# A change to a kernel

A Trainium2 kernel in raw Bass. Each change is traced through the code before it is run; then its result is given, and at the end why.

## The inputs

The reference program's inputs, by name, type and shape:

~~~text
r_dense_t: float32 [512, 256]
ids: int32 [512, 26]
tbl_0: float32 [1000, 64]
tbl_1: float32 [125000, 64]
tbl_2: float32 [1000, 64]
tbl_3: float32 [12500, 64]
tbl_4: float32 [12500, 64]
tbl_5: float32 [12500, 64]
tbl_6: float32 [1000, 64]
tbl_7: float32 [12500, 64]
tbl_8: float32 [1000, 64]
tbl_9: float32 [1250, 64]
tbl_10: float32 [125000, 64]
tbl_11: float32 [1250, 64]
tbl_12: float32 [1250, 64]
tbl_13: float32 [1000, 64]
tbl_14: float32 [1000, 64]
tbl_15: float32 [1250, 64]
tbl_16: float32 [1000, 64]
tbl_17: float32 [1250, 64]
tbl_18: float32 [125000, 64]
tbl_19: float32 [1000, 64]
tbl_20: float32 [1250, 64]
tbl_21: float32 [1000, 64]
tbl_22: float32 [12500, 64]
tbl_23: float32 [1000, 64]
tbl_24: float32 [1000, 64]
tbl_25: float32 [1000, 64]
W_top1: float32 [768, 512]
b_top1: float32 [512]
W_top2: float32 [512, 256]
b_top2: float32 [256]
W_top3: float32 [256, 1]
L0_rec_Wd: float32 [128, 256]
L0_rec_gd: float32 [128]
L0_rec_bd: float32 [128]
L0_rec_Ws: float32 [128, 64]
L0_rec_gs: float32 [128]
L0_rec_bs: float32 [128]
L0_rec_Wsi: float32 [32, 26]
L0_rec_gsi: float32 [32]
L0_rec_bsi: float32 [32]
L0_rec_Wl: float32 [512, 528]
L0_rec_gl: float32 [512]
L0_rec_bl: float32 [512]
~~~

## The kernel

This version passes the check below. Parts that the changes do not touch are left out, as marked.

~~~python
from contextlib import ExitStack
import numpy as np
import concourse.bass as bass
from concourse import mybir
ALU = mybir.AluOpType
ACT = mybir.ActivationFunctionType
AX = mybir.AxisListType
F32 = mybir.dt.float32
I32 = mybir.dt.int32
P = 128
VOCAB = [1000, 125000, 1000, 12500, 12500, 12500, 1000, 12500, 1000, 1250, 125000, 1250, 1250, 1000,
         1000, 1250, 1000, 1250, 125000, 1000, 1250, 1000, 12500, 1000, 1000, 1000]
NF = len(VOCAB)
D = 64
EW = 128
PR = 32
B = 512
CHUNKS = B // P
HALF = P // 2
TILES = HALF * NF // P
QUARTERS = 4
QB = HALF // QUARTERS
SLOTS = CHUNKS * QUARTERS
SPAN = 6
MAXD = 512
USED = 384
DENSE = 256
H1 = 512
H2 = 256
BANDS = 4
BAND = PR // BANDS
MOMENTS = PR + 2
KU = USED // P
KD = DENSE // P
EPS = 1e-5
def pair_pieces():
    pieces, at = [], 0
    for band in (0, 1, 3, 2):
        pair, end = BAND * BAND * band, PR * BAND
        while pair < end:
            number = min(end - pair, P - at % P)
            pieces.append((at // P, at % P, band, pair, number))
            at, pair = at + number, pair + number
    assert at % P == 0
    return pieces
PIECES = pair_pieces()
KZ = PIECES[-1][0] + 1
MOVES = 16 * (len(PIECES) + 1)
LAST_BY_SP = [piece for piece in PIECES if piece[0] % 2 == 0]
LAST_BY_ACT = [piece for piece in PIECES if piece[0] % 2 == 1]
def first_sample(t):
    return P * t // NF
def tiles_of(q):
    end = [-(-(q1 + 1) * QB * NF // P) for q1 in range(QUARTERS)]
    begin = end[q - 1] if q else 0
    return begin, end[q] - begin
def mix_parts(q):
    parts = []
    for t in range(TILES):
        lo = max(q * QB, first_sample(t))
        hi = min((q + 1) * QB, (P * (t + 1) - 1) // NF + 1)
        if lo < hi:
            parts.append((t, lo - first_sample(t), lo - q * QB, hi - lo))
    return parts
PACK = {}
# ... lines 66 to 69 left out
PACKED = max(end for _, end in PACK.values())
PAIR_PACK = {}
# ... lines 72 to 75 left out
PAIR_COLUMNS = max(end for _, end in PAIR_PACK.values())
def tower(nc, table, ids, offs, small, row_w, owner, dense_t, wd_t, pairs, wl, w1, w2, z_dram, s_dram, out):
    with ExitStack() as ctx:
        def sb(name, shape, dt=F32):
            return ctx.enter_context(nc.sbuf_tensor(name, shape, dt))
        def psum(name, shape):
            return ctx.enter_context(nc.psum_tensor(name, shape, F32))
        def sem(name):
            return ctx.enter_context(nc.semaphore(name))
        turn_ps = psum("turn_ps", [P, 512])
        quad_ps = psum("quad_ps", [P, 512])
        mix_ps = psum("mix_ps", [P, 512])
        dots_ps = psum("dots_ps", [P, 512])
        proj_ps = psum("proj_ps", [P, 2, 512])
        o_ps = psum("o_ps", [P, 512])
        o_turn_ps = psum("o_turn_ps", [P, 512])
        dense_ps = [o_ps[:], o_turn_ps[:], o_ps[:], o_turn_ps[:]]
        x_ps = dots_ps
        xsum_ps = dots_ps
        moment_ps = o_ps[0:MOMENTS, :]
        h1_ps = [quad_ps[:], mix_ps[:], turn_ps[:], proj_ps[:, 0, :]]
        h2_ps = [dots_ps[:], proj_ps[:, 1, :]]
        h2_last_ps = o_turn_ps
        h1_early_ps = o_turn_ps
        y_ps = dots_ps[0:1, P * (CHUNKS - 1):P * CHUNKS]
        y_early_ps = turn_ps[0:1, :]
        ids_sb = sb("ids_sb", [P, CHUNKS * TILES * 2], I32)
        offs_sb = sb("offs_sb", [P, CHUNKS * TILES * 2], I32)
        rows_sb = sb("rows_sb", [P, CHUNKS * TILES * 2], I32)
        e_rows = sb("e_rows", [P, CHUNKS, TILES, 2 * D])
        e_unit = sb("e_unit", [P, TILES, 2 * D])
        e_cols = sb("e_cols", [P, 2, 4 * P])
        e_prod = sb("e_prod", [P, 4 * 2, D])
        var_n = sb("var_n", [P, 8])
        std_n = sb("std_n", [P, 8])
# ... lines 111 to 118 left out
        moments = sb("moments", [MOMENTS, CHUNKS, 4, PR])
        z_pairs = sb("z_pairs", [P, KZ, 4, PR])
        moment_cols = sb("moment_cols", [MOMENTS, P])
        z_last = sb("z_last", [P, KZ, 4, PR])
        moment_last = sb("moment_last", [MOMENTS, P])
        small_sb = sb("small_sb", [P, PACKED])
# ... lines 125 to 169 left out
        h1_dense = sb("h1_dense", [P, H1 // P, B])
# ... lines 171 to 182 left out
        mixed, f_ready, projected, sq_ready, ssq_ready, stdp_ready = (
            sem(n) for n in ("mixed", "f_ready", "projected", "sq_ready", "ssq_ready", "stdp_ready"))
        y_ready, x_placed, dotted, z_saved, z_moved = (
            sem(n) for n in ("y_ready", "x_placed", "dotted", "z_saved", "z_moved"))
# ... lines 187 to 198 left out
        h1_done, h1_ready, h2_done, h2_ready, top_done, y_done = (
            sem(n) for n in ("h1_done", "h1_ready", "h2_done", "h2_ready", "top_done", "y_done"))
        early_done, early_added, top_early_done, y_early_done = (
            sem(n) for n in ("early_done", "early_added", "top_early_done", "y_early_done"))
        block = ctx.enter_context(nc.Block())
        def place(s):
            return s // QUARTERS, s % QUARTERS
        def wait(eng, semaphore, count):
            if not isinstance(count, int) or count > 0:
                eng.wait_ge(semaphore, count)
        def is_last(chunk):
            return isinstance(chunk, int) and chunk == CHUNKS - 1
        def o_turned_to(chunk, j):
            if is_last(chunk) and j == KU - 1:
                return h1_ps[H1 // P - 1][:, 0:P]
            return o_turn_ps[:, P * j:P * (j + 1)]
        def read_piece(eng, chunk, pairs_on_rows, piece, semaphore):
            t, row, band, pair, number = piece
            eng.dma_start(pairs_on_rows[row:row + number, t, :, :],
                          z_dram[chunk, band, :, :].rearrange("(k p) (c g) -> (p c) k g", k=4, g=PR)[pair:pair + number, :, :]
                          ).then_inc(semaphore, 16)
        def read_moments(eng, chunk, semaphore):
            eng.dma_start(moments[0:PR, chunk, :, :], s_dram[chunk, :, :].rearrange("(k p) g -> p k g", k=4)
                          ).then_inc(semaphore, 16)
        @block.sync
        def _(sp):
# ... lines 225 to 240 left out
            def write_z(chunk):
                sp.wait_ge(z_saved, chunk * QUARTERS + QUARTERS)
                mine = z_mine[:, bass.ds(chunk, 1), :, :]
                sp.dma_start(z_dram[bass.ds(chunk, 1), :, :, :].rearrange("s b p n -> p (s b) n"),
                             mine[:, :, 1:PR + 1, :].rearrange("p s (b c) g -> p (s b) (c g)", b=BANDS)).then_inc(z_out, 16)
                sp.dma_start(s_dram[bass.ds(chunk, 1), :, :].rearrange("s p g -> p (s g)"),
                             mine[:, :, 0, :].rearrange("p s g -> p (s g)")).then_inc(z_out, 16)
                sp.wait_ge(z_out, chunk * 32 + 32)
            def read_z(chunk):
                for piece in PIECES:
                    read_piece(sp, chunk, z_pairs, piece, z_moved)
                read_moments(sp, chunk, z_moved)
# ... lines 253 to 259 left out
            last = CHUNKS - 1
            sp.wait_ge(z_saved, SLOTS)
            sp.dma_start(z_dram[last, :, :, :].rearrange("b p n -> p b n"),
                         z_mine[:, last, 1:PR + 1, :].rearrange("p (b c) g -> p b (c g)", b=BANDS)).then_inc(z_last_out, 16)
# ... lines 264 to 267 left out
            read_moments(sp, last, s_last_in)
            sp.wait_ge(y_early_done, 1)
            sp.wait_ge(y_done, 1)
            sp.dma_start(out, y_out[:]).then_inc(out_done, 16)
            sp.wait_ge(out_done, 16)
        @block.gpsimd
        def _(pool):
            pool.memset(ones[:], 1.0).then_inc(consts, 1)
            pool.memset(eps[:], EPS).then_inc(consts, 1)
            pool.memset(gram[:], 0.0).then_inc(consts, 1)
            pool.memset(proj_w[:], 0.0).then_inc(consts, 1)
            pool.memset(feats[:, :, :, 0], 1.0).then_inc(consts, 1)
            pool.wait_ge(rows_ready, 1)
            def after_round(i):
                if i >= 1:
                    pool.wait_ge(dotted, i)
                elif i == 0:
                    pool.wait_ge(mixed, 1)
            for chunk in range(CHUNKS):
                for q in range(QUARTERS):
                    after_round(chunk * QUARTERS + q - 2)
                    t0, nt = tiles_of(q)
                    for t in range(t0, t0 + nt):
                        for ab in range(2):
                            col = (chunk * TILES + t) * 2 + ab
                            pool.indirect_dma_start(
                                out=e_rows[:, chunk, t, D * ab:D * (ab + 1)], out_offset=None, in_=table,
                                in_offset=bass.IndirectOffsetOnAxis(ap=rows_sb[:, col:col + 1], axis=0),
                            ).then_inc(gathered[chunk][q], 16)
        @block.tensor
        def _(pe):
# ... lines 299 to 301 left out
            pe.matmul(quad_ps[:, 0:PR], ones[0:NF, :], wsi_c[:], start=True, stop=True).then_inc(prep_pe, 1)
            pe.transpose(turn_ps[:, 0:D], ws_c[:], eye_sb[0:D, 0:D]).then_inc(prep_pe, 1)
            pe.wait_ge(prep_act, 2)
            pe.matmul(mix_ps[:, 0:D], ws_rows[:].rearrange("p a d -> p (a d)"), ws_rows[:, 0, :], start=True,
# ... lines 306 to 313 left out
            def top_dense(j):
                if j >= 2:
                    pe.wait_ge(dense_saved, j - 1)
                for c in range(KD):
                    mm = pe.matmul(dense_ps[j], w1_sb[:, KU + c, P * j:P * (j + 1)], dense_sb[:, c, :],
                                   start=(c == 0), stop=(c == KD - 1))
                mm.then_inc(dense_done, 1)
            pe.wait_ge(w1_dense_in, 16)
            top_dense(0)
            pe.wait_ge(prep_act, 6)
            pe.matmul(proj_ps[:, 1, :], ones[:], x_sq[:], start=True, stop=True).then_inc(prep_pe, 1)
            def sum_x():
                pe.wait_ge(x_ready, 1)
                pe.matmul(xsum_ps[:], ones[:], x_sb[:], start=True, stop=True).then_inc(xsum_done, 1)
            def weigh_moments(first, number):
                pe.wait_ge(wl_in, 16 * 3)
                pe.wait_ge(pick_ready, 1)
                pe.wait_ge(dense_saved, H1 // P)
                for c in range(first, first + number):
                    mm = pe.matmul(moment_ps, pick[:, c, :], wl_sb[:, c, :], start=(c == 0), stop=(c == KZ - 1))
                if first + number == KZ:
                    mm.then_inc(moment_done, 1)
            def turn(s):
                chunk, q = place(s)
                t0, nt = tiles_of(q)
                pe.wait_ge(gathered[chunk][q], 32 * nt)
                wait(pe, cols_ready, s)
                for t in range(nt):
                    mm = pe.transpose(turn_ps[:, P * t:P * (t + 1)], e_rows[:, chunk, t0 + t, :], eye_sb)
                mm.then_inc(turned, 1)
            def mix(s):
                _, q = place(s)
                pe.wait_ge(unit_ready, s + 1)
                wait(pe, f_ready, 2 * s)
                for n, (t, lo, at, number) in enumerate(mix_parts(q)):
                    mm = pe.matmul(mix_ps[:, PR * at:PR * (at + number)], e_unit[:, t, :],
                                   mixw_sb[:, t, lo:lo + number, :].rearrange("k b p -> k (b p)"),
                                   start=(n == 0), stop=(n == len(mix_parts(q)) - 1), skip_group_check=True)
                mm.then_inc(mixed, 1)
            def quad(s):
                _, q = place(s)
                _, nt = tiles_of(q)
                pe.wait_ge(cols_ready, s + 1)
                wait(pe, var_ready, s)
                for t in range(nt):
                    mm = pe.matmul(quad_ps[:, P * t:P * (t + 1)], e_cols[:, q % 2, P * t:P * (t + 1)], gram[:],
                                   start=True, stop=True)
                mm.then_inc(quad_done, 1)
            def dots(s):
                _, q = place(s)
                if s == 0:
                    pe.wait_ge(xsum_saved, 1)
                pe.wait_ge(y_ready, 2 * s + 2)
                pe.wait_ge(x_placed, s + 1)
                wait(pe, z_saved, s)
                for g in range(2 * QB // 4):
                    for k in range(4):
                        f = feats[:, q % 2, 4 * g + k, :]
                        mm = pe.matmul(dots_ps[PR * k:PR * (k + 1), (PR + 1) * g:(PR + 1) * (g + 1)], f[:, 2:PR + 2],
                                       f[:, 0:PR + 1], start=True, stop=True)
                mm.then_inc(dotted, 1)
            def project(s, ab):
                _, q = place(s)
                wait(pe, y_ready, 2 * s - 1 + ab)
                pe.wait_ge(f_ready, 2 * s + ab + 1)
                pe.matmul(proj_ps[:, ab, :], proj_w[:], f_sb[:, q % 2, ab, :], start=True,
                          stop=True).then_inc(projected, 1)
            def linear(chunk, part=range(KZ + 1)):
                pe.wait_ge(wl_ready, KZ)
                pe.wait_ge(moment_ready, 1)
                wait(pe, o_scaled, chunk)
                if not is_last(chunk):
                    pe.wait_ge(z_moved, chunk * MOVES + MOVES)
                pairs_on_rows, moments_on_rows = (z_last, moment_last) if is_last(chunk) else (z_pairs, moment_cols)
                for c in part:
                    if is_last(chunk) and c < KZ:
                        pe.wait_ge(z_last_in[c], 16 * sum(piece[0] == c for piece in PIECES))
                    if c < KZ:
                        pe.matmul(o_ps[:], pairs_on_rows[:, c, :, :].rearrange("p k g -> p (k g)"), wl_sb[:, c, :],
                                  start=(c == 0), stop=False)
                    else:
                        pe.wait_ge(moments_ready, chunk + 1)
                        pe.matmul(o_ps[:], moments_on_rows[:], moment_w[:], start=False, stop=True).then_inc(o_done, 1)
            def turn_o(chunk):
                pe.wait_ge(o_scaled, chunk + 1)
                wait(pe, o_saved, chunk)
                if chunk == 1:
                    pe.wait_ge(early_added, 2)
                if chunk == 2:
                    pe.wait_ge(early_added, 3)
                if is_last(chunk):
                    pe.wait_ge(h1_summed, H1 // P)
                for j in range(KU):
                    mm = pe.transpose(o_turned_to(chunk, j), o_unit[:, P * j:P * (j + 1)], eye_sb)
                mm.then_inc(o_turned, 1)
            def top_1(j, first, number):
                for c in range(KU):
                    mm = pe.matmul(h1_ps[j][:, P * first:P * (first + number)], w1_sb[:, c, P * j:P * (j + 1)],
                                   o_sb[:, c, P * first:P * (first + number)], start=(c == 0), stop=(c == KU - 1))
                return mm
            def top_early(chunk, j):
                pe.wait_ge(w1_in, 16)
                pe.wait_ge(o_saved, chunk + 1)
                for c in range(KU):
                    mm = pe.matmul(h1_early_ps[:, P * j:P * (j + 1)], w1_sb[:, c, P * j:P * (j + 1)],
                                   o_sb[:, c, P * chunk:P * (chunk + 1)], start=(c == 0), stop=(c == KU - 1))
                return mm
            for i in range(SLOTS - 1):
                turn(i)
                if i >= 1:
                    project(i - 1, 0)
                quad(i)
                if i >= 1:
                    project(i - 1, 1)
                if i in (6, 10, 14):
                    linear(i // 4 - 1, range(0, 2))
                if i in (7, 11):
                    linear(i // 4 - 1, range(3, 5))
                if i in (8, 12):
                    turn_o(i // 4 - 2)
                if i in (9, 13):
                    top_early(i // 4 - 2, 0)
                    top_early(i // 4 - 2, 1)
                mix(i)
                if i == 1:
                    sum_x()
                if i < 3:
                    top_dense(i + 1)
                if i == 3:
                    weigh_moments(0, 3)
                if i == 4:
                    weigh_moments(3, KZ - 3)
                if i in (6, 10, 14):
                    linear(i // 4 - 1, range(2, 3))
                if i in (7, 11):
                    linear(i // 4 - 1, range(5, KZ + 1))
                if i in (9, 13):
                    top_early(i // 4 - 2, 2).then_inc(early_done, 1)
                if i == 10:
                    top_early(0, 3).then_inc(early_done, 1)
                if i == SLOTS - 2:
                    project(i, 0)
                    project(i, 1)
                if i >= 1:
                    dots(i - 1)
            last = SLOTS - 1
            turn(last)
            linear(CHUNKS - 2, range(3, 4))
            quad(last)
            linear(CHUNKS - 2, range(4, KZ + 1))
            dots(last - 1)
            mix(last)
            project(last, 0)
            project(last, 1)
            pe.wait_ge(w1_in, 16)
            pe.wait_ge(var_ready, SLOTS)
            pe.wait_ge(cols_ready, SLOTS)
            turn_o(CHUNKS - 2)
            pe.wait_ge(o_saved, CHUNKS - 1)
            pe.wait_ge(f_ready, 2 * SLOTS)
            for j in range(2):
                top_1(j, CHUNKS - 2, 1).then_inc(h1_done, 1)
            dots(last)
            top_1(2, CHUNKS - 2, 1).then_inc(h1_done, 1)
            top_1(3, 1, CHUNKS - 2).then_inc(h1_done, 1)
            def top_2(first, number, turn, part=range(H1 // P)):
                for c in part:
                    pe.wait_ge(h1_ready, H1 // P * turn + c + 1)
                    for j in range(H2 // P):
                        to = (h2_last_ps[:, P * j:P * (j + 1)] if turn else h2_ps[j][:, P * first:P * (first + number)])
                        mm = pe.matmul(to, w2_sb[:, c, P * j:P * (j + 1)],
                                       h1_sb[:, c, P * first:P * (first + number)],
                                       start=(c == 0 and not (turn and j)),
                                       stop=(c == H1 // P - 1), skip_group_check=True)
                        if c == H1 // P - 1:
                            mm.then_inc(h2_done, 1)
            def top_3(first, number, turn):
                pe.wait_ge(h2_ready, H2 // P * (turn + 1))
                for c in range(H2 // P):
                    mm = pe.matmul(y_ps if turn else y_early_ps[:, P * first:P * (first + number)], w3_sb[:, c:c + 1],
                                   h2_sb[:, c, P * first:P * (first + number)], start=(c == 0), stop=(c == H2 // P - 1))
                return mm
            pe.wait_ge(w2_in, 16)
            pe.wait_ge(z_saved, SLOTS)
            top_2(0, CHUNKS - 1, 0)
            linear(CHUNKS - 1)
            top_3(0, CHUNKS - 1, 0).then_inc(top_early_done, 1)
            turn_o(CHUNKS - 1)
            pe.wait_ge(o_saved, CHUNKS)
            pe.wait_ge(o_saved_dve, 1)
            for j in range(H1 // P):
                if j == 2:
                    pe.wait_ge(y_early_done, 1)
                top_1(j, CHUNKS - 1, 1).then_inc(h1_done, 1)
            top_2(CHUNKS - 1, 1, 1)
            top_3(CHUNKS - 1, 1, 1).then_inc(top_done, 1)
        @block.scalar
        def _(act):
            act.wait_ge(consts, 5)
            act.activation(x_std[:, 0:1], eps[:, 0:1], ACT.Sqrt)
            act.wait_ge(small_in, 16)
            act.wait_ge(prep_pe, 1)
            for half in range(2):
                for ab in range(2):
# ... lines 518 to 520 left out
            act.wait_ge(prep_pe, 2)
            act.copy(ws_rows[:], turn_ps[:, 0:D].unsqueeze(1).to_broadcast([P, 2, D])).then_inc(prep_act, 1)
            act.activation(ws_grows[:], turn_ps[:, 0:D], ACT.Copy, scale=gs_sb[:, 0:1]).then_inc(prep_act, 1)
            act.wait_ge(prep_pe, 3)
            act.copy(gram[0:D, 0:D], mix_ps[0:D, 0:D])
# ... lines 526 to 531 left out
            act.wait_ge(prep_pe, 6)
            act.activation(x_std[:], proj_ps[:, 1, :], ACT.Sqrt, bias=eps[:, 0:1], scale=1.0 / EW).then_inc(prep_act, 1)
            def save_dense(j):
                act.wait_ge(dense_done, j + 1)
                act.copy(h1_dense[:, j, :], dense_ps[j]).then_inc(dense_saved, 1)
            save_dense(0)
            def square(s, ab):
                wait(act, ssq_ready, 2 * (s - 1) + ab + 1)
                act.wait_ge(projected, 2 * s + ab + 1)
                act.activation(y_sq[:, QB * ab:QB * (ab + 1), :].rearrange("p b q -> p (b q)"),
                               proj_ps[:, ab, :], ACT.Square).then_inc(sq_ready, 1)
            def save_cols(s):
                _, q = place(s)
                _, nt = tiles_of(q)
                act.wait_ge(turned, s + 1)
                wait(act, quad_done, s - 1)
                act.copy(e_cols[:, q % 2, 0:P * nt], turn_ps[:, 0:P * nt]).then_inc(cols_ready, 1)
            def save_f(s):
                _, q = place(s)
                act.wait_ge(mixed, s + 1)
                wait(act, projected, 2 * s - 2)
                for ab in range(2):
                    act.copy(f_sb[0:D, q % 2, ab, :], mix_ps[D * ab:D * (ab + 1), :]).then_inc(f_ready, 1)
            def root_n(s):
                act.wait_ge(var_ready, s + 1)
                act.activation(std_n[:], var_n[:], ACT.Sqrt, bias=eps[:, 0:1], scale=1.0 / EW).then_inc(std_ready, 1)
            def root_p(s):
                act.wait_ge(ssq_ready, 2 * s + 2)
                act.activation(std_p[:], var_p[:], ACT.Sqrt, bias=eps[:, 0:1], scale=1.0 / PR).then_inc(stdp_ready, 1)
            def place_x(s):
                chunk, q = place(s)
                act.wait_ge(x_ready, 1)
                wait(act, dotted, s - 1)
                x = x_sb[:].rearrange("p (s k q a i) -> p s k q a i", s=CHUNKS, k=4, q=QUARTERS, a=2)
                for ab in range(2):
                    src = x[:, bass.ds(chunk, 1), :, q, ab, :].rearrange("p s k i -> p (s i) k")
                    last = act.copy(feats[:, q % 2, QB * ab:QB * (ab + 1), 1].rearrange("p (i k) -> p i k", k=4), src)
                last.then_inc(x_placed, 1)
            def save_z(s):
                chunk, q = place(s)
                act.wait_ge(dotted, s + 1)
                n = 2 * QB // 4
                act.copy(z_mine[:, bass.ds(chunk, 1), :, n * q:n * (q + 1)].rearrange("p s c g -> p (s c) g"),
                         dots_ps[:, 0:(PR + 1) * n].rearrange("p (g c) -> p c g", c=PR + 1)).then_inc(z_saved, 1)
            def save_xsum():
                act.wait_ge(xsum_done, 1)
                act.copy(moments[PR:PR + 1, :, :, :].rearrange("p s k g -> p (s k g)"),
                         xsum_ps[PR:PR + 1, :]).then_inc(xsum_saved, 1)
            def save_moment_w():
                act.wait_ge(moment_done, 1)
                act.activation(moment_w[:], moment_ps, ACT.Copy, scale=gsi_m[0:MOMENTS, :]).then_inc(moment_saved, 1)
            def gain_wl(first, number):
                act.wait_ge(wl_mean_ready, 1)
                act.wait_ge(moment_done, 1)
                for c in range(first, first + number):
                    act.activation(wl_sb[:, c, :], wl_sb[:, c, :], ACT.Identity, bias=wl_bias[:, c:c + 1],
                                   scale=wl_gain[:, c:c + 1]).then_inc(wl_ready, 1)
            def take_moments(chunk):
                if is_last(chunk):
                    act.wait_ge(s_last_in, 16)
                else:
                    act.wait_ge(z_moved, chunk * MOVES + MOVES)
                    wait(act, o_done, chunk)
                act.copy((moment_last if is_last(chunk) else moment_cols)[:],
                         moments[:, chunk, :, :].rearrange("p k g -> p (k g)")).then_inc(moments_ready, 1)
            def square_o(chunk):
                act.wait_ge(o_done, chunk + 1)
                act.activation(o_sq[:], o_ps[:], ACT.Square, accum_out=o_var[:]).then_inc(osq_done, 1)
            def root_o(chunk):
                act.wait_ge(osq_done, chunk + 1)
                act.activation(o_std[:], o_var[:], ACT.Sqrt, bias=eps[:, 0:1], scale=1.0 / MAXD).then_inc(ostd_done, 1)
            def scale_o(chunk):
                act.wait_ge(orstd_done, chunk + 1)
                act.activation(o_unit[:], o_ps[:, 0:USED], ACT.Copy, scale=o_rstd[:, 0:1]).then_inc(o_scaled, 1)
            def save_o(chunk):
                act.wait_ge(o_turned, chunk + 1)
                for j in range(KU - 1 if is_last(chunk) else KU):
                    last_copy = act.activation(o_sb[:, j, P * chunk:P * (chunk + 1)], o_turned_to(chunk, j),
                                               ACT.Identity, bias=bl_sb[:, j:j + 1], scale=gl_sb[:, j:j + 1])
                last_copy.then_inc(o_saved, 1)
            def end_round(i):
                square(i, 1)
                place_x(i)
                root_p(i)
            for i in range(SLOTS - 1):
                save_cols(i)
                if i >= 1:
                    square(i - 1, 0)
                root_n(i)
                if i >= 1:
                    end_round(i - 1)
                save_f(i)
                if i == 1:
                    save_xsum()
                if i < 3:
                    save_dense(i + 1)
                if i == 4:
                    save_moment_w()
                if i == 5:
                    gain_wl(0, KZ)
                if i in (6, 10, 14):
                    take_moments((i - 6) // 4)
                if i in (7, 11):
                    square_o(i // 4 - 1)
                    root_o(i // 4 - 1)
                    scale_o(i // 4 - 1)
                if i in (8, 12):
                    save_o(i // 4 - 2)
                if i == SLOTS - 2:
                    square(i, 0)
                    end_round(i)
                if i >= 1:
                    save_z(i - 1)
            last = SLOTS - 1
            save_cols(last)
            root_n(last)
            place_x(last)
            square_o(CHUNKS - 2)
            root_o(CHUNKS - 2)
            save_f(last)
            save_z(last - 1)
            square(last, 0)
            square(last, 1)
            root_p(last)
            save_o(CHUNKS - 2)
            save_z(last)
            act.wait_ge(z_saved, SLOTS)
            act.dma_start(s_dram[CHUNKS - 1, :, :], z_mine[:, CHUNKS - 1, 0, :]).then_inc(s_last_out, 16)
            def relu_1(j, first, number, turn):
                act.wait_ge(early_added, 3)
                act.wait_ge(h1_summed, H1 // P * turn + j + 1)
                at = slice(P * first, P * (first + number))
                act.activation(h1_sb[:, j, at], h1_dense[:, j, at], ACT.Relu,
                               bias=b1_sb[:, j:j + 1]).then_inc(h1_ready, 1)
            def relu_2(j, first, number, turn):
                act.wait_ge(h2_done, H2 // P * 2 if turn else j + 1)
                at = slice(P * first, P * (first + number))
                act.activation(h2_sb[:, j, at], h2_last_ps[:, P * j:P * (j + 1)] if turn else h2_ps[j][:, at], ACT.Relu,
                               bias=b2_sb[:, j:j + 1]).then_inc(h2_ready, 1)
            for j in range(3):
                relu_1(j, 0, CHUNKS - 1, 0)
            act.wait_ge(z_last_out, 16)
            for piece in LAST_BY_ACT:
                read_piece(act, CHUNKS - 1, z_last, piece, z_last_in[piece[0]])
            relu_1(3, 0, CHUNKS - 1, 0)
            relu_2(0, 0, CHUNKS - 1, 0)
            take_moments(CHUNKS - 1)
            square_o(CHUNKS - 1)
            root_o(CHUNKS - 1)
            scale_o(CHUNKS - 1)
            save_o(CHUNKS - 1)
            for j in range(H1 // P):
                relu_1(j, CHUNKS - 1, 1, 1)
            for j in range(H2 // P):
                relu_2(j, CHUNKS - 1, 1, 1)
            act.wait_ge(top_done, 1)
            act.copy(y_out[:, P * (CHUNKS - 1):B], y_ps).then_inc(y_done, 1)
        @block.vector
        def _(dve):
            links = [0]
            def link(instruction):
                links[0] += 1
                instruction.then_inc(chain, 1)
                dve.wait_ge(chain, links[0])
            def centre(out, in_, mean, width):
                link(dve.tensor_reduce(mean, in_, AX.X, ALU.add))
                link(dve.tensor_scalar(mean, mean, 1.0 / width, None, ALU.mult))
                return dve.tensor_tensor(out, in_, mean.unsqueeze(2).to_broadcast(list(in_.shape)), ALU.subtract)
            dve.wait_ge(ids_in, 32)
            dve.tensor_tensor(rows_sb[:], ids_sb[:], offs_sb[:], ALU.add).then_inc(rows_ready, 1)
            dve.wait_ge(small_in, 16)
            centre(ws_c[:].unsqueeze(1), ws_sb[0:D, :].unsqueeze(1), ws_mean[:], EW).then_inc(prep_dve, 1)
# ... lines 704 to 715 left out
            def norm_x():
                dve.wait_ge(prep_act, 7)
                link(dve.reciprocal(x_rstd[:], x_std[:]))
                link(dve.tensor_tensor(x_unit[:], x_ps[:], x_rstd[:], ALU.mult))
                dve.tensor_scalar(x_sb[:], x_unit[:], gd_sb[:, 0:1], bd_sb[:, 0:1], ALU.mult,
                                  ALU.add).then_inc(x_ready, 1)
            def variance_p(s, ab):
                wait(dve, stdp_ready, s)
                dve.wait_ge(sq_ready, 2 * s + ab + 1)
                dve.tensor_reduce(var_p[:, QB * ab:QB * (ab + 1)], y_sq[:, QB * ab:QB * (ab + 1), :], AX.X,
                                  ALU.add).then_inc(ssq_ready, 1)
            def variance_n(s):
                chunk, q = place(s)
                t0, nt = tiles_of(q)
                dve.wait_ge(quad_done, s + 1)
                wait(dve, std_ready, s)
                dve.wait_ge(gathered[chunk][q], 32 * nt)
                dve.tensor_tensor(e_prod[:, 0:2 * nt, :].rearrange("p a d -> p (a d)"), quad_ps[:, 0:P * nt],
                                  e_rows[:, chunk, t0:t0 + nt, :].rearrange("p t d -> p (t d)"), ALU.mult).then_inc(prod_done, 1)
                dve.wait_ge(prod_done, s + 1)
                dve.tensor_reduce(var_n[:, 0:2 * nt], e_prod[:, 0:2 * nt, :], AX.X, ALU.add).then_inc(var_ready, 1)
            def invert_p(s):
                dve.wait_ge(stdp_ready, s + 1)
                dve.reciprocal(rstd_p[:], std_p[:]).then_inc(rstdp_done, 1)
            def norm_p(s):
                _, q = place(s)
                wide = [P, QB, PR]
                dve.wait_ge(rstdp_done, s + 1)
                wait(dve, dotted, s - 1)
                for ab in range(2):
                    dve.tensor_tensor(feats[:, q % 2, QB * ab:QB * (ab + 1), 2:PR + 2],
                                      proj_ps[:, ab, :].rearrange("p (b q) -> p b q", q=PR),
                                      rstd_p[:, QB * ab:QB * (ab + 1)].unsqueeze(2).to_broadcast(wide),
                                      ALU.mult).then_inc(y_ready, 1)
            def norm_n(s):
                chunk, q = place(s)
                t0, nt = tiles_of(q)
                dve.wait_ge(std_ready, s + 1)
                dve.reciprocal(rstd_n[:], std_n[:]).then_inc(rstdn_done, 1)
                dve.wait_ge(rstdn_done, s + 1)
                wait(dve, mixed, s - QUARTERS + 1 + (q < QUARTERS - 1))
                dve.tensor_tensor(e_unit[:, t0:t0 + nt, :].rearrange("p t (a d) -> p (t a) d", d=D),
                                  e_rows[:, chunk, t0:t0 + nt, :].rearrange("p t (a d) -> p (t a) d", d=D),
                                  rstd_n[:, 0:2 * nt].unsqueeze(2).to_broadcast([P, 2 * nt, D]),
                                  ALU.mult).then_inc(unit_ready, 1)
            def mean_wl(first, number):
                dve.wait_ge(wl_in, 16 * 3)
                dve.tensor_reduce(wl_mean[:, first:first + number], wl_sb[:, first:first + number, :], AX.X,
                                  ALU.add).then_inc(wl_summed, 1)
                if first + number == KZ:
                    dve.wait_ge(wl_summed, 2)
                    link(dve.tensor_scalar(wl_mean[:], wl_mean[:], -1.0 / MAXD, None, ALU.mult))
                    dve.tensor_tensor(wl_bias[:], wl_mean[:], wl_gain[:], ALU.mult).then_inc(wl_mean_ready, 1)
            def choose_moments():
                dve.wait_ge(pairs_in, 16)
                shape = [P, KZ, MOMENTS]
                link(dve.tensor_tensor(pick_p[:], is_p.rearrange("p (k m) -> p k m", m=MOMENTS),
                                       bsi_c.unsqueeze(2).to_broadcast(shape), ALU.mult))
                link(dve.tensor_tensor(pick_c[:], is_c.rearrange("p (k m) -> p k m", m=MOMENTS),
                                       bsi_p.unsqueeze(2).to_broadcast(shape), ALU.mult))
                link(dve.tensor_tensor(pick[:], pick_p[:], pick_c[:], ALU.add))
                link(dve.tensor_tensor(one_w[:], bsi_p, bsi_c, ALU.mult))
                dve.tensor_scalar(pick[:, :, MOMENTS - 1], one_w[:], float(EW), None, ALU.mult).then_inc(pick_ready, 1)
                link(dve.tensor_tensor(wl_gain[:], gsi_p, gsi_c, ALU.mult))
            def centre_moment_w():
                dve.wait_ge(moment_saved, 1)
                link(dve.tensor_reduce(moment_mean[:], moment_w[:], AX.X, ALU.add))
                link(dve.tensor_scalar(moment_mean[:], moment_mean[:], 1.0 / MAXD, None, ALU.mult))
                dve.tensor_scalar(moment_w[:], moment_w[:], moment_mean[:, 0:1], None,
                                  ALU.subtract).then_inc(moment_ready, 1)
            def invert_o(chunk):
                dve.wait_ge(ostd_done, chunk + 1)
                dve.reciprocal(o_rstd[:], o_std[:]).then_inc(orstd_done, 1)
            def save_o(chunk):
                j = KU - 1
                dve.wait_ge(o_turned, chunk + 1)
                dve.tensor_scalar(o_sb[:, j, P * chunk:P * (chunk + 1)], o_turned_to(chunk, j),
                                  gl_sb[:, j:j + 1], bl_sb[:, j:j + 1], ALU.mult, ALU.add).then_inc(o_saved_dve, 1)
            def scale_o(chunk):
                dve.wait_ge(orstd_done, chunk + 1)
                dve.tensor_scalar(o_unit[:], o_ps[:, 0:USED], o_rstd[:, 0:1], None, ALU.mult).then_inc(o_scaled, 1)
            def relu_2(j, first, number):
                dve.wait_ge(h2_done, j + 1)
                at = slice(P * first, P * (first + number))
                dve.tensor_scalar(h2_sb[:, j, at], h2_ps[j][:, at], b2_sb[:, j:j + 1], 0.0, ALU.add,
                                  ALU.max).then_inc(h2_ready, 1)
            early = [0]
            def add_early(chunk, j, number):
                early[0] += 1
                dve.wait_ge(early_done, early[0])
                at = slice(P * chunk, P * (chunk + 1))
                dve.tensor_tensor(h1_dense[:, j:j + number, at],
                                  h1_early_ps[:, P * j:P * (j + number)].rearrange("p (j b) -> p j b", b=P),
                                  h1_dense[:, j:j + number, at], ALU.add).then_inc(early_added, 1)
            for i in range(SLOTS):
                variance_n(i)
                if 1 <= i < SLOTS - 1:
                    variance_p(i - 1, 0)
                norm_n(i)
                if 1 <= i < SLOTS - 1:
                    variance_p(i - 1, 1)
                    invert_p(i - 1)
                    norm_p(i - 1)
                if i == SLOTS - 2:
                    variance_p(i, 0)
                    variance_p(i, 1)
                    invert_p(i)
                    norm_p(i)
                if i == 0:
                    norm_x()
                if i in (7, 11):
                    invert_o(i // 4 - 1)
                if i in (9, 13):
                    add_early(i // 4 - 2, 0, 3)
                if i == 10:
                    add_early(0, 3, 1)
                if i == 1:
                    choose_moments()
                if i == 3:
                    mean_wl(0, 3)
                if i == 4:
                    mean_wl(3, KZ - 3)
                if i == 5:
                    centre_moment_w()
            last = SLOTS - 1
            invert_o(CHUNKS - 2)
            scale_o(CHUNKS - 2)
            variance_p(last, 0)
            variance_p(last, 1)
            invert_p(last)
            norm_p(last)
            def add_dense(first, number, turn):
                for j in range(H1 // P):
                    dve.wait_ge(h1_done, H1 // P * turn + j + 1)
                    at = slice(P * (first if turn or j < 3 else 1), P * (first + number))
                    dve.tensor_tensor(h1_dense[:, j, at], h1_ps[j][:, at], h1_dense[:, j, at],
                                      ALU.add).then_inc(h1_summed, 1)
            add_dense(CHUNKS - 2, 1, 0)
            relu_2(1, 0, CHUNKS - 1)
            invert_o(CHUNKS - 1)
            save_o(CHUNKS - 1)
            dve.wait_ge(top_early_done, 1)
            dve.tensor_copy(y_out[:, 0:P * (CHUNKS - 1)], y_early_ps[:, 0:P * (CHUNKS - 1)]).then_inc(y_early_done, 1)
            add_dense(CHUNKS - 1, 1, 1)
def kernel(**inputs):
    import concourse.bacc as bacc
    from concourse.bass_utils import run_bass_kernel_spmd
    a = {k: np.asarray(v) for k, v in inputs.items()}
    def by_partition(m):
        return np.ascontiguousarray(m.reshape(-1, P, m.shape[1]).transpose(1, 0, 2))
    def columns(v):
        return np.ascontiguousarray(v.reshape(-1, P).T)
    order = np.arange(B).reshape(CHUNKS, 2, QUARTERS, QB // 4, 4).transpose(0, 4, 2, 1, 3).reshape(-1)
    small = np.zeros((P, PACKED), np.float32)
    def put(name, v):
        begin, end = PACK[name]
        small[:v.shape[0], begin:end] = v
# ... lines 873 to 889 left out
    first = np.array([first_sample(t) for t in range(TILES)])[:, None]
    owner = ((sample - first)[:, :, None] == np.arange(SPAN)).astype(np.float32).transpose(1, 0, 2)
    p_of, c_of = np.zeros((P, KZ), int), np.zeros((P, KZ), int)
    for t, row, band, pair, number in PIECES:
# ... lines 894 to 924 left out
    args = [nc.dram_tensor(f"{name}_dram", v.shape, mybir.dt.from_np(v.dtype), kind="ExternalInput").ap()
            for name, v in arrays.items()]
    args.append(nc.dram_tensor("z_dram", (CHUNKS, BANDS, P, BAND * PR), F32).ap())
    args.append(nc.dram_tensor("s_dram", (CHUNKS, P, PR), F32).ap())
    args.append(nc.dram_tensor("out_dram", (1, B), F32, kind="ExternalOutput").ap())
# ... lines 930 to 935 left out
~~~

## The check

Each version is built for the chip and then run in the instruction-level simulator with its race detector on. The run must end, and the outputs must be finite and agree with the reference within bounds. A version can fail by a data race, a semaphore race, a deadlock, NaN or inf, wrong values, a read of memory that it has not written, or a refusal by the build. The simulator fills memory that was never written with NaN and refuses most reads of bytes that still belong to an earlier tile.

## Change 1, to the kernel above

~~~diff
--- before.py
+++ after.py
@@ -98,7 +98,7 @@
         h2_last_ps = o_turn_ps
         h1_early_ps = o_turn_ps
         y_ps = dots_ps[0:1, P * (CHUNKS - 1):P * CHUNKS]
-        y_early_ps = turn_ps[0:1, :]
+        y_early_ps = proj_ps[0:1, 1, :]
         ids_sb = sb("ids_sb", [P, CHUNKS * TILES * 2], I32)
         offs_sb = sb("offs_sb", [P, CHUNKS * TILES * 2], I32)
         rows_sb = sb("rows_sb", [P, CHUNKS * TILES * 2], I32)
@@ -279,10 +279,10 @@
             pool.memset(feats[:, :, :, 0], 1.0).then_inc(consts, 1)
             pool.wait_ge(rows_ready, 1)
             def after_round(i):
-                if i >= 1:
-                    pool.wait_ge(dotted, i)
-                elif i == 0:
-                    pool.wait_ge(mixed, 1)
+                if i >= 2:
+                    pool.wait_ge(dotted, i - 1)
+                elif i >= 0:
+                    pool.wait_ge(mixed, i + 1)
             for chunk in range(CHUNKS):
                 for q in range(QUARTERS):
                     after_round(chunk * QUARTERS + q - 2)
@@ -397,10 +397,8 @@
             def turn_o(chunk):
                 pe.wait_ge(o_scaled, chunk + 1)
                 wait(pe, o_saved, chunk)
-                if chunk == 1:
-                    pe.wait_ge(early_added, 2)
-                if chunk == 2:
-                    pe.wait_ge(early_added, 3)
+                if chunk in (1, 2):
+                    pe.wait_ge(early_added, chunk)
                 if is_last(chunk):
                     pe.wait_ge(h1_summed, H1 // P)
                 for j in range(KU):
@@ -425,13 +423,13 @@
                 quad(i)
                 if i >= 1:
                     project(i - 1, 1)
-                if i in (6, 10, 14):
-                    linear(i // 4 - 1, range(0, 2))
                 if i in (7, 11):
-                    linear(i // 4 - 1, range(3, 5))
+                    linear(i // 4 - 1, range(0, 1))
                 if i in (8, 12):
+                    linear(i // 4 - 2, range(3, 4))
+                if i in (9, 13):
                     turn_o(i // 4 - 2)
-                if i in (9, 13):
+                if i in (10, 14):
                     top_early(i // 4 - 2, 0)
                     top_early(i // 4 - 2, 1)
                 mix(i)
@@ -443,39 +441,40 @@
                     weigh_moments(0, 3)
                 if i == 4:
                     weigh_moments(3, KZ - 3)
-                if i in (6, 10, 14):
-                    linear(i // 4 - 1, range(2, 3))
                 if i in (7, 11):
-                    linear(i // 4 - 1, range(5, KZ + 1))
-                if i in (9, 13):
-                    top_early(i // 4 - 2, 2).then_inc(early_done, 1)
+                    linear(i // 4 - 1, range(1, 3))
+                if i in (8, 12):
+                    linear(i // 4 - 2, range(4, KZ + 1))
                 if i == 10:
+                    top_early(0, 2)
                     top_early(0, 3).then_inc(early_done, 1)
-                if i == SLOTS - 2:
-                    project(i, 0)
-                    project(i, 1)
-                if i >= 1:
-                    dots(i - 1)
+                if i >= 2:
+                    dots(i - 2)
             last = SLOTS - 1
+            project(last - 1, 0)
+            dots(last - 2)
+            project(last - 1, 1)
             turn(last)
+            linear(CHUNKS - 2, range(0, 1))
+            quad(last)
+            linear(CHUNKS - 2, range(1, 3))
+            mix(last)
             linear(CHUNKS - 2, range(3, 4))
-            quad(last)
-            linear(CHUNKS - 2, range(4, KZ + 1))
-            dots(last - 1)
-            mix(last)
             project(last, 0)
             project(last, 1)
+            dots(last - 1)
+            linear(CHUNKS - 2, range(4, KZ + 1))
+            top_early(1, 2)
+            top_early(1, 3).then_inc(early_done, 1)
+            dots(last)
+            turn_o(CHUNKS - 2)
             pe.wait_ge(w1_in, 16)
             pe.wait_ge(var_ready, SLOTS)
             pe.wait_ge(cols_ready, SLOTS)
-            turn_o(CHUNKS - 2)
+            pe.wait_ge(f_ready, 2 * SLOTS)
             pe.wait_ge(o_saved, CHUNKS - 1)
-            pe.wait_ge(f_ready, 2 * SLOTS)
-            for j in range(2):
+            for j in range(H1 // P):
                 top_1(j, CHUNKS - 2, 1).then_inc(h1_done, 1)
-            dots(last)
-            top_1(2, CHUNKS - 2, 1).then_inc(h1_done, 1)
-            top_1(3, 1, CHUNKS - 2).then_inc(h1_done, 1)
             def top_2(first, number, turn, part=range(H1 // P)):
                 for c in part:
                     pe.wait_ge(h1_ready, H1 // P * turn + c + 1)
@@ -495,16 +494,15 @@
                 return mm
             pe.wait_ge(w2_in, 16)
             pe.wait_ge(z_saved, SLOTS)
-            top_2(0, CHUNKS - 1, 0)
+            top_2(0, CHUNKS - 1, 0, range(0, 2))
             linear(CHUNKS - 1)
-            top_3(0, CHUNKS - 1, 0).then_inc(top_early_done, 1)
+            top_2(0, CHUNKS - 1, 0, range(2, 4))
             turn_o(CHUNKS - 1)
             pe.wait_ge(o_saved, CHUNKS)
             pe.wait_ge(o_saved_dve, 1)
             for j in range(H1 // P):
-                if j == 2:
-                    pe.wait_ge(y_early_done, 1)
                 top_1(j, CHUNKS - 1, 1).then_inc(h1_done, 1)
+            top_3(0, CHUNKS - 1, 0).then_inc(top_early_done, 1)
             top_2(CHUNKS - 1, 1, 1)
             top_3(CHUNKS - 1, 1, 1).then_inc(top_done, 1)
         @block.scalar
@@ -629,36 +627,39 @@
                     save_moment_w()
                 if i == 5:
                     gain_wl(0, KZ)
-                if i in (6, 10, 14):
-                    take_moments((i - 6) // 4)
                 if i in (7, 11):
-                    square_o(i // 4 - 1)
-                    root_o(i // 4 - 1)
-                    scale_o(i // 4 - 1)
+                    take_moments(i // 4 - 1)
                 if i in (8, 12):
+                    square_o(i // 4 - 2)
+                    root_o(i // 4 - 2)
+                    scale_o(i // 4 - 2)
+                if i in (9, 13):
                     save_o(i // 4 - 2)
-                if i == SLOTS - 2:
-                    square(i, 0)
-                    end_round(i)
-                if i >= 1:
-                    save_z(i - 1)
+                if i >= 2:
+                    save_z(i - 2)
             last = SLOTS - 1
+            square(last - 1, 0)
+            save_z(last - 2)
+            square(last - 1, 1)
+            place_x(last - 1)
             save_cols(last)
+            root_p(last - 1)
             root_n(last)
+            take_moments(CHUNKS - 2)
+            save_f(last)
             place_x(last)
+            square(last, 0)
+            square(last, 1)
+            save_z(last - 1)
+            root_p(last)
             square_o(CHUNKS - 2)
             root_o(CHUNKS - 2)
-            save_f(last)
-            save_z(last - 1)
-            square(last, 0)
-            square(last, 1)
-            root_p(last)
-            save_o(CHUNKS - 2)
             save_z(last)
             act.wait_ge(z_saved, SLOTS)
             act.dma_start(s_dram[CHUNKS - 1, :, :], z_mine[:, CHUNKS - 1, 0, :]).then_inc(s_last_out, 16)
+            save_o(CHUNKS - 2)
             def relu_1(j, first, number, turn):
-                act.wait_ge(early_added, 3)
+                act.wait_ge(early_added, 2)
                 act.wait_ge(h1_summed, H1 // P * turn + j + 1)
                 at = slice(P * first, P * (first + number))
                 act.activation(h1_sb[:, j, at], h1_dense[:, j, at], ACT.Relu,
@@ -668,18 +669,19 @@
                 at = slice(P * first, P * (first + number))
                 act.activation(h2_sb[:, j, at], h2_last_ps[:, P * j:P * (j + 1)] if turn else h2_ps[j][:, at], ACT.Relu,
                                bias=b2_sb[:, j:j + 1]).then_inc(h2_ready, 1)
-            for j in range(3):
+            for j in range(2):
                 relu_1(j, 0, CHUNKS - 1, 0)
             act.wait_ge(z_last_out, 16)
             for piece in LAST_BY_ACT:
                 read_piece(act, CHUNKS - 1, z_last, piece, z_last_in[piece[0]])
-            relu_1(3, 0, CHUNKS - 1, 0)
-            relu_2(0, 0, CHUNKS - 1, 0)
+            for j in range(2, 4):
+                relu_1(j, 0, CHUNKS - 1, 0)
             take_moments(CHUNKS - 1)
             square_o(CHUNKS - 1)
             root_o(CHUNKS - 1)
             scale_o(CHUNKS - 1)
             save_o(CHUNKS - 1)
+            relu_2(0, 0, CHUNKS - 1, 0)
             for j in range(H1 // P):
                 relu_1(j, CHUNKS - 1, 1, 1)
             for j in range(H2 // P):
@@ -799,36 +801,29 @@
                 at = slice(P * first, P * (first + number))
                 dve.tensor_scalar(h2_sb[:, j, at], h2_ps[j][:, at], b2_sb[:, j:j + 1], 0.0, ALU.add,
                                   ALU.max).then_inc(h2_ready, 1)
-            early = [0]
-            def add_early(chunk, j, number):
-                early[0] += 1
-                dve.wait_ge(early_done, early[0])
+            def add_early(chunk):
+                dve.wait_ge(early_done, chunk + 1)
                 at = slice(P * chunk, P * (chunk + 1))
-                dve.tensor_tensor(h1_dense[:, j:j + number, at],
-                                  h1_early_ps[:, P * j:P * (j + number)].rearrange("p (j b) -> p j b", b=P),
-                                  h1_dense[:, j:j + number, at], ALU.add).then_inc(early_added, 1)
+                dve.tensor_tensor(h1_dense[:, :, at], h1_early_ps[:].rearrange("p (j b) -> p j b", b=P),
+                                  h1_dense[:, :, at], ALU.add).then_inc(early_added, 1)
             for i in range(SLOTS):
+                if i == SLOTS - 1:
+                    variance_p(i - 1, 0)
+                    variance_p(i - 1, 1)
                 variance_n(i)
+                norm_n(i)
                 if 1 <= i < SLOTS - 1:
                     variance_p(i - 1, 0)
-                norm_n(i)
-                if 1 <= i < SLOTS - 1:
                     variance_p(i - 1, 1)
+                if i >= 1:
                     invert_p(i - 1)
                     norm_p(i - 1)
-                if i == SLOTS - 2:
-                    variance_p(i, 0)
-                    variance_p(i, 1)
-                    invert_p(i)
-                    norm_p(i)
                 if i == 0:
                     norm_x()
-                if i in (7, 11):
-                    invert_o(i // 4 - 1)
-                if i in (9, 13):
-                    add_early(i // 4 - 2, 0, 3)
+                if i in (8, 12):
+                    invert_o(i // 4 - 2)
                 if i == 10:
-                    add_early(0, 3, 1)
+                    add_early(0)
                 if i == 1:
                     choose_moments()
                 if i == 3:
@@ -838,25 +833,26 @@
                 if i == 5:
                     centre_moment_w()
             last = SLOTS - 1
-            invert_o(CHUNKS - 2)
-            scale_o(CHUNKS - 2)
             variance_p(last, 0)
             variance_p(last, 1)
             invert_p(last)
             norm_p(last)
+            invert_o(CHUNKS - 2)
+            scale_o(CHUNKS - 2)
+            add_early(1)
             def add_dense(first, number, turn):
                 for j in range(H1 // P):
                     dve.wait_ge(h1_done, H1 // P * turn + j + 1)
-                    at = slice(P * (first if turn or j < 3 else 1), P * (first + number))
+                    at = slice(P * first, P * (first + number))
                     dve.tensor_tensor(h1_dense[:, j, at], h1_ps[j][:, at], h1_dense[:, j, at],
                                       ALU.add).then_inc(h1_summed, 1)
             add_dense(CHUNKS - 2, 1, 0)
-            relu_2(1, 0, CHUNKS - 1)
             invert_o(CHUNKS - 1)
             save_o(CHUNKS - 1)
+            relu_2(1, 0, CHUNKS - 1)
+            add_dense(CHUNKS - 1, 1, 1)
             dve.wait_ge(top_early_done, 1)
             dve.tensor_copy(y_out[:, 0:P * (CHUNKS - 1)], y_early_ps[:, 0:P * (CHUNKS - 1)]).then_inc(y_early_done, 1)
-            add_dense(CHUNKS - 1, 1, 1)
 def kernel(**inputs):
     import concourse.bacc as bacc
     from concourse.bass_utils import run_bass_kernel_spmd
~~~

### Trace

1. The diff in order.
- `y_early_ps` moves from bank `turn_ps` to row 0 of `proj_ps` bank 1.
- `after_round` waits on `mixed` for i = 0, 1 and on `dotted` i-1 later.
- `turn_o` waits for `early_added` chunk in place of 2 and 3.
- PE loop: `linear`, `turn_o` and `top_early` move one round later and are split anew. `dots` runs two rounds behind, and `project(14)` moves past the loop.
- PE tail: `top_early(1, 2..3)`, `dots(last)` before `turn_o(2)`, `top_1` for all four j on chunk 2 only, `top_2` split around `linear(3)`, `top_3` early moved after `top_1`, and a `y_early_done` wait removed.
- ACT: the same delays, `relu_2(0)` after `save_o(3)`, and a `relu_1` threshold of 2.
- DVE: `add_early(chunk)` covers all j, `variance_p` follows `norm_n`, and the tail is reordered.

2. Coverage. Bands 0, 1, 3, 2 give 256+192+64+128 = 640 rows, so KZ = 5, with six pieces and MOVES = 112. `linear` for chunks 0 and 1 takes c = 0; 1,2; 3; 4,5 in rounds 7/8 and 11/12. Chunk 2 takes the same split in the tail. Every c appears once, and c = 5 carries `stop=True`. `dots` runs 0..12 in the loop, then 13, 14, 15; `save_z` matches. `square`, `root_p` and `place_x` cover 0..13, then 14 and 15. `variance_p` covers 0..13, 14 at i = 15, then 15. `invert_p` and `norm_p` cover 0..14, then 15.

3. Is `feats` (two slots) overwritten too early with dots a round later? `norm_p(s)` has `wait(dve, dotted, s - 1)`, so dots(s-2) is finished, the last user of slot s%2. `place_x(s)` waits for the same count. In round 8, norm_p(7) needs dotted 6, that is dots(5), issued in PE round 7. No cycle arises. The last cases are place_x(15) with dotted 14 = dots(13), and norm_p(15) with dotted 14. Both precede PE's project(15).

4. Rounds 0 to 2. `sum_x` writes `dots_ps` at i = 1; dots(0) now comes at i = 2 and still waits for `xsum_saved` 1. It needs y_ready 2 (norm_p(0), DVE round 1) and x_placed 1 (ACT round 1). `save_z(0)` in ACT round 2 waits for dotted 1. Pool: slot 2 waits for mixed 1, slot 3 for mixed 2, slot 4 for dotted 1 from PE round 2. Each is earlier than the turn that needs its gather. `e_rows` has a place for each chunk and tile, so these waits protect no bytes.

5. Middle round 8. PE: turn, project(7,0), quad(8), project(7,1), linear(0,3), mix(8), linear(0,4..5), dots(6). c = 5 needs `moments_ready` 1 from ACT round 7, which waits only for z_moved 112. That in turn needs z_saved 4, from save_z(3) in ACT round 5. ACT round 8 goes through root_p(7) and save_f(8), then square_o(0) on o_done 1. `scale_o(0)` waits for DVE `invert_o(0)`, placed after norm_p(7), whose waits are met. The DVE reorder is also sound: norm_n(8) needs root_n(8), issued before root_p(7), and root_p(7) needs variance_p(7,1), which DVE issues after norm_n(8).

6. Is `o_ps` safe while its group stays open over two rounds? Dense and moment users end by i = 4, and centre_moment_w gives `moment_ready`. linear(1) waits for o_scaled 1 and linear(2) for o_scaled 2. `z_pairs` reuse sits in SP lines left out (253 to 259). The printed order still helps: z_saved 8 is reached by save_z(7) in ACT round 9, after square_o(0) waited for o_done 1.

7. `o_turn_ps` for chunk 0: turn_o(0) in round 9, save_o(0) in ACT round 9, `top_early` in round 10 after o_saved 1, early_done 1, add_early(0). turn_o(1) in round 13 waits for early_added 1. For chunk 1: top_early(1,0..1) in round 14 and j = 2, 3 in the tail give early_done 2; add_early(1) gives 2, which turn_o(2) waits for. `relu_1` waits for 2, now the full total. Chunks 0 and 1 receive all four j, chunk 2 gets its sum from `top_1(j, 2, 1)`, so none is added twice or missed.

8. Tail, tested for a cycle.
- PE project(14,0) needs y_ready 27, f_ready 29; dots(13) needs y_ready 28, x_placed 14, z_saved 13. All come from round 14.
- ACT square(14,0), save_z(13) on dotted 14, square(14,1), place_x(14), save_cols(15) on turned 16. DVE variance_p(14) precedes variance_n(15), so root_p(14) gets ssq_ready 30.
- quad(15) gets cols_ready 16; root_n(15) gives std_ready 16; mix(15) gets unit_ready 16.
- take_moments(2) waits for z_moved 336 and o_done 2, then save_f(15). project(15,0) waits for y_ready 29 from norm_p(14,0).
- save_z(14) waits for dots(14), which needs y_ready 30 and z_saved 14. root_p(15) gets ssq_ready 32.
- linear(2) ends and square_o(2) runs; dots(15) needs y_ready 32 and z_saved 15; save_z(15) follows. DVE invert_o(2), scale_o(2), add_early(1) release turn_o(2), then save_o(2).
No wait points backwards.

9. Do `top_1` writes on chunk 2 collide with readers? The Trainium skill's PSUM page makes two engines on one bank and quadrant an error. quad_ps is released by var_ready 16, mix_ps by f_ready 32, turn_ps by cols_ready 16. For `proj_ps` bank 0 the last reader is norm_p(15,0), and dots(15), earlier on PE, waited for y_ready 32. The fourth j is closed too.

10. After that: top_2 c = 0, 1 opens groups in dots_ps (z_saved 16) and proj_ps bank 1 (y_ready 32). linear(3) writes only o_ps, so no start flag clears those groups. ACT issues relu_1(2), relu_1(3) and take_moments(3) without needing PE's later top_2. turn_o(3) waits for h1_summed 4 before writing proj_ps bank 0; DVE save_o(3) reads it, and PE waits for o_saved_dve 1. DVE reaches save_o(3) before relu_2(1), ACT save_o(3) before relu_2(0), so neither blocks on h2_done.

11. The removed `y_early_done` wait guarded turn_ps, which no longer holds y. The new place, proj_ps bank 1, was read by DVE relu_2(1); `top_3` waits for h2_ready 2. Can ACT alone supply both increments? Its turn-1 relu_2 needs h2_done 4, issued only after this top_3. After it PE writes o_turn_ps and dots_ps, never bank 1, while DVE copies y. add_dense for turn 1 precedes that copy and needs only h1_done 5..8, issued before top_3. SP still waits for y_early_done and y_done.

12. `std_p`, `rstd_p` and `o_unit`: root_p(s) waits for variance_p(s,1), behind norm_p(s-1), which itself waited for rstdp_done s. scale_o(2) on DVE follows ostd_done 3, given by ACT after save_o(1) saw o_turned 2. scale_o(3) comes after save_o(2). All ordered.

13. Weighing: no fault found. The riskiest new access is the early y row in proj_ps bank 1, closed by `pe.wait_ge(h2_ready, H2 // P * (turn + 1))`. The remaining doubt is the unseen SP lines. The forecast is that the version passes.

Verdict before the run: it passes the check (chance of passing: 91 in 100).

### Result

The version passed the check. It also gave the right result on a Trainium2 chip.

## Why change 1 passed

A near version deadlocked:

~~~text
DeadlockException: Deadlock detected!
simulate(): machine quiescent with 6 timeline(s) still parked — deadlock:
  Core 0: ACT waits for DVE, DVE waits for PE, PE waits for ACT.
  Core 0: ACT is stuck at I-2016 (Activation, kernel.py:560): ssq_ready (Sem141) is 28 and must be >= 30. DVE I-2511 (TensorReduce, kernel.py:729) would add 1, but comes 7 instructions after I-2500, where DVE is stuck; 3 more instructions would add to it.
  Core 0: DVE is stuck at I-2500 (EventSemaphore, just before kernel.py:737): quad_done (Sem133) is 15 and must be >= 16. PE I-1413 (Matmult, kernel.py:359) would add 1, but comes 3 instructions after I-1410, where PE is stuck.
[cut]
~~~

From that version to this one:

~~~diff
--- before.py
+++ after.py
@@ -99,5 +99,5 @@
         h1_early_ps = o_turn_ps
         y_ps = dots_ps[0:1, P * (CHUNKS - 1):P * CHUNKS]
-        y_early_ps = turn_ps[0:1, :]
+        y_early_ps = proj_ps[0:1, 1, :]
         ids_sb = sb("ids_sb", [P, CHUNKS * TILES * 2], I32)
         offs_sb = sb("offs_sb", [P, CHUNKS * TILES * 2], I32)
@@ -498,12 +498,10 @@
             linear(CHUNKS - 1)
             top_2(0, CHUNKS - 1, 0, range(2, 4))
-            top_3(0, CHUNKS - 1, 0).then_inc(top_early_done, 1)
             turn_o(CHUNKS - 1)
             pe.wait_ge(o_saved, CHUNKS)
             pe.wait_ge(o_saved_dve, 1)
             for j in range(H1 // P):
-                if j == 2:
-                    pe.wait_ge(y_early_done, 1)
                 top_1(j, CHUNKS - 1, 1).then_inc(h1_done, 1)
+            top_3(0, CHUNKS - 1, 0).then_inc(top_early_done, 1)
             top_2(CHUNKS - 1, 1, 1)
             top_3(CHUNKS - 1, 1, 1).then_inc(top_done, 1)
@@ -645,6 +643,6 @@
             square(last - 1, 1)
             place_x(last - 1)
+            save_cols(last)
             root_p(last - 1)
-            save_cols(last)
             root_n(last)
             take_moments(CHUNKS - 2)
@@ -810,9 +808,13 @@
                                   h1_dense[:, :, at], ALU.add).then_inc(early_added, 1)
             for i in range(SLOTS):
+                if i == SLOTS - 1:
+                    variance_p(i - 1, 0)
+                    variance_p(i - 1, 1)
                 variance_n(i)
                 norm_n(i)
-                if i >= 1:
+                if 1 <= i < SLOTS - 1:
                     variance_p(i - 1, 0)
                     variance_p(i - 1, 1)
+                if i >= 1:
                     invert_p(i - 1)
                     norm_p(i - 1)
@@ -849,7 +851,7 @@
             save_o(CHUNKS - 1)
             relu_2(1, 0, CHUNKS - 1)
+            add_dense(CHUNKS - 1, 1, 1)
             dve.wait_ge(top_early_done, 1)
             dve.tensor_copy(y_out[:, 0:P * (CHUNKS - 1)], y_early_ps[:, 0:P * (CHUNKS - 1)]).then_inc(y_early_done, 1)
-            add_dense(CHUNKS - 1, 1, 1)
 def kernel(**inputs):
     import concourse.bacc as bacc
~~~

The easiest place to break was round 15, where three in-order queues depend on each other. DVE now issues `variance_p(i - 1, 0)` and `variance_p(i - 1, 1)` under `if i == SLOTS - 1:` before `variance_n(i)`. They need only the squares of slot 14 and `stdp_ready` 14, which ACT issues before `root_p(last - 1)`, so `ssq_ready` reaches 30 and ACT passes `root_p(last - 1)`.

In the near version they came after `variance_n(15)` and `norm_n(15)`, and ACT issued `root_p(last - 1)` before `save_cols(last)`. The message shows ACT at `ssq_ready` 28 of 30. DVE is stuck at `quad_done` 15 of 16, ahead of the reduce that would add to `ssq_ready`. PE is stuck three instructions before the matmul that would add to `quad_done`, likely on `pe.wait_ge(cols_ready, s + 1)` with s = 15. That increment is `save_cols(last)`, behind ACT's stuck instruction.

Of the two reorderings, DVE's and ACT's, the DVE move is the needed one. With only the ACT swap, `norm_n(15)` would wait for `std_ready` 16 from `root_n(last)`, behind `root_p(last - 1)`, while `variance_p(14)` stood behind `norm_n(15)` (not run). The rule, that a queue cannot pass its own blocked wait, is seen in the code and message.

The trace in hindsight. The forecast was right. Step 8 decided it: "DVE variance_p(14) precedes variance_n(15), so root_p(14) gets ssq_ready 30", followed by cols_ready 16 and std_ready 16. These close the cycle that the near version met; the recount gives 28 increments through slot 13 and 30 after slot 14. The last sentence of step 3, "Both precede PE's project(15)", holds only for the awaited dots(13): norm_p(15) reads what project(15) writes, so it comes after. Its conclusion, that no cycle arises, stands. Step 13 ranks the y row in `proj_ps` bank 1 as riskiest, while the near run broke at the order named in step 8. Step 6 rested partly on SP lines left out; the simulator pass settles the doubt for the check, and the right result on the chip agrees.

To carry over. When software pipelining shifts work by a round, walk the last round across all in-order queues. Check that each reduction which releases another engine stands before, not behind, a wait that can be met only once that other engine has gone on.
